# RWKV-style layer: token-shift mixing, decayed linear attention, group norm, channel mixing

A Trainium2 kernel in raw Bass, and a series of changes to it. Each change is traced through the code, then its result is given.

The kernel walks 16 blocks of two 128-token sequences, each token 512 wide, and every engine follows its own order list (`PE_ORDER`, `ACT_ORDER`, `DVE_ORDER`, `POOL_ORDER`, `SP_ORDER`) once per step from -2 to 17. `AHEAD` gives the block offset at which each stage runs, so one step holds stages of several blocks; the first and last four steps are written out and the middle runs in a `Fori` of two steps. Dense products rotate over two PSUM pairs, while the attention scores and their outputs have PSUM tensors of their own. The decayed attention is built from products over spans of 2, 4, 16 and 64 tokens, made by `chain` on the vector engine and the r stages on GpSimd. Ordering comes from semaphores, most of whose counts grow with the block number, through `Block.count`.

## The inputs

The reference program's inputs, by name, type and shape:

~~~text
x: float32 [32, 128, 512]
ctx_2048: float32 [32, 128, 512]
L0_xattn_ln1_w: float32 [512]
L0_xattn_ln1_b: float32 [512]
L0_xattn_ln2_w: float32 [512]
L0_xattn_ln2_b: float32 [512]
L0_xattn_maa_x: float32 [512]
L0_xattn_maa_w1: float32 [512, 160]
L0_xattn_maa_w2: float32 [5, 32, 512]
L0_xattn_maa_stack: float32 [5, 512]
L0_xattn_time_decay: float32 [512]
L0_xattn_decay_w1: float32 [512, 64]
L0_xattn_decay_w2: float32 [64, 512]
L0_xattn_faaaa: float32 [32, 16]
L0_xattn_Wr: float32 [512, 512]
L0_xattn_Wk: float32 [512, 512]
L0_xattn_Wv: float32 [512, 512]
L0_xattn_Wg: float32 [512, 512]
L0_xattn_Wo: float32 [512, 512]
L0_xattn_gn_w: float32 [512]
L0_xattn_gn_b: float32 [512]
L0_xattn_ffn_maa_k: float32 [512]
L0_xattn_ffn_maa_r: float32 [512]
L0_xattn_ffn_Wk: float32 [512, 512]
L0_xattn_ffn_Wr: float32 [512, 512]
L0_xattn_ffn_Wv: float32 [512, 512]
~~~

## The kernel

This version passes the check below. Parts that the changes do not touch are left out, as marked.

~~~python
from contextlib import ExitStack
import concourse.bass as bass
from concourse import mybir
F32 = mybir.dt.float32
ALU = mybir.AluOpType
ACT = mybir.ActivationFunctionType
AX = mybir.AxisListType
P = 128
E = 512
G = E // P
S = 16
HG = P // S
L = 128
L1 = L + 1
BATCH = 32
NB = 2
TB = NB * L
NBLK = BATCH // NB
MAA = 32
DEC = 64
EPS = 1e-5
UNITS = NB * G
R64B, R16C, R4C, R64A, R128B, RST = 0, 64, 160, 256, 320, 384
RMW = 256
REC4, END4 = 28, (0, 4, 16, 28)
REC16, END16 = 112, (0, 16, 64, 112)
NK, NR, NBON = 25, 7, 3
LN1W, LN1B, LN2W, LN2B, MAAX, MK, MW, MV, MR, MG, TD, FAAAA, GNW, GNB, FMK, FMR = range(16)
MIXES = {"mixW": (MW, 1, 0, 0), "mixK": (MK, 0, 1, 1), "mixG": (MG, 4, 0, 2),
         "mixR": (MR, 3, 1, 3), "mixV": (MV, 2, 0, 4)}
WR, WK, WV, WG, WO, FWK, FWR, FWV = range(8)
DENSE = {"k": (WK, 1, 1), "g": (WG, 0, 2), "r": (WR, 1, 3), "v": (WV, 0, 4)}
TASKS = ["mixW", "wv", "z", "mixK", "c02_1", "mixG", "decay", "k", "yT", "g", "c1v_1", "mixR",
         "wo", "mixV", "r", "x2T", "v", "xT", "c02_0", "kk", "c1v_0", "rr", "h"]
AHEAD = {name: 1 for name in TASKS} | {
    "wv": -2, "c02_1": 0, "c1v_1": 0, "yT": -1, "wo": -1, "x2T": -1, "kk": -1, "rr": -1,
    "xT": 2, "h": 2,
    "chain1": 0, "chain1b": 0, "chain0": 1, "chain0b": 1, "rch1": 0, "rch1b": 0, "rch0": 1, "rch0b": 1,
    "ln1_stats": 2, "ln1": 2, "ln2_stats": -1, "ln2": -1, "att1": -1, "att0": 0,
    "gn_sum": -1, "gn_sub": -1, "gn_square": -1, "gn_var": -1, "gn_std": -1, "gn_rec": -1, "gn_scale": -1,
    "x": 2, "out": -2, "x2": -1, "vtm1": 0, "vtm0": 1, "bon1": 0, "bon0": 1}
PE_ORDER = ["mixW", "V7", "wv.0", "A0", "wv.1", "z", "V0", "mixK", "c02_1", "A1", "mixG", "V1", "decay",
            "A2", "k.0", "k.1", "yT", "V2", "g.0", "g.1", "c1v_1", "A3", "mixR", "wo.0", "V3", "wo.1",
            "mixV", "A4", "r.0", "r.1", "V4", "x2T", "A5", "v.0", "v.1", "xT", "V5", "c02_0", "A6",
            "kk.0", "kk.1", "c1v_0", "V6", "rr.0", "rr.1", "h", "A7"]
ACT_ORDER = ["att1", "E0", "gn_square", "z", "gn_std", "E1", "decay", "E2", "k", "yT", "g", "vtm1", "E3",
             "E4", "r", "x2T", "E5", "v", "xT", "E6", "att0", "kk", "vtm0", "rr", "h", "E7"]
DVE_ORDER = ["mixW", "gn_sum", "chain1", "wv", "gn_var", "mixK", "c02_1", "gn_rec", "mixG", "chain1b",
             "ln1_stats", "ln1", "g", "c1v_1", "mixR", "wo", "ln2_stats", "mixV", "ln2", "chain0",
             "x2T", "c02_0", "xT", "chain0b", "c1v_0"]
POOL_ORDER = ["mixW", "gn_sub", "rch1", "wv", "mixK", "gn_scale", "mixG", "c02_1", "rch1b", "ln1_stats",
              "yT", "bon1", "mixR", "ln2_stats", "mixV", "rch0", "c02_0", "rch0b", "bon0"]
SP_ORDER = ["x", "M1", "M2", "out", "x2", "M3", "M4", "M5", "M6", "M7", "M0"]
class Block:
    def __init__(self, reg, mul, off):
        self.reg, self.mul, self.off = reg, mul, off
    def plus(self, n):
        return Block(self.reg, self.mul, self.off + n)
    def index(self):
        return self.off if self.reg is None else self.reg * self.mul + self.off
    def count(self, per, more):
        c = self.off * per + more
        return c if self.reg is None else self.reg * (self.mul * per) + c
    def past(self, per, more):
        return self.reg is not None or self.off * per + more > 0
def build(nc, A):
    ctx = ExitStack()
    with ctx:
        def sb(name, shape, dt=F32):
            return ctx.enter_context(nc.sbuf_tensor(name, shape, dt))
        def sem(name):
            return ctx.enter_context(nc.semaphore(name))
# ... lines 73 to 106 left out
        t2 = sb("t2", [P, G * L // 2])
        t4 = sb("t4", [P, G * L // 4])
        cu = sb("cu", [P, G * 8, 4])
        du = sb("du", [P, G * 2, 5])
# ... lines 111 to 135 left out
        pair = [ctx.enter_context(nc.psum_tensor(f"pair{p}", [P, 2, 512], F32)) for p in range(2)]
        at_ps = ctx.enter_context(nc.psum_tensor("at_ps", [P, 2, 512], F32))
        att_ps = [ctx.enter_context(nc.psum_tensor(f"att_ps{b}", [P, E], F32)) for b in range(NB)]
        (sel_in, lora_in, setup, x_in, prev1_in, prev0_in, xres_in, out_done,
         stat1, aggr1, eps1, rstd1_ready, xn_ready, prev1_put, xnT_ready, sx_ready, u_ready, h_ready,
         mix_ready, x5_ready, zt_ready, ew_ready, w_ready, k_ready, v_ready, r_ready, sg_ready,
         g_ready) = [sem(n) for n in (
            "sel_in", "lora_in", "setup", "x_in", "prev1_in", "prev0_in", "xres_in", "out_done",
            "stat1", "aggr1", "eps1", "rstd1_ready", "xn_ready", "prev1_put",
            "xnT_ready", "sx_ready", "u_ready", "h_ready", "mix_ready", "x5_ready", "zt_ready",
            "ew_ready", "w_ready", "k_ready", "v_ready", "r_ready", "sg_ready", "g_ready")]
        kchain, rchain, m0_ready, m2_ready, m1_ready, bon, vtm_ready, levels_done, at_ready, read_done = [
            sem(n) for n in ("kchain", "rchain", "m0_ready", "m2_ready", "m1_ready", "bon", "vtm_ready",
                             "levels_done", "at_ready", "read_done")]
        wts_in = [sem(f"wts_in{m}") for m in range(8)]
        s0_in = [sem(f"s0_in{q}") for q in range(4)]
        rm_in = [sem(f"rm_in{p}") for p in range(2)]
        (att_ready, gsum_ready, gmean_ready, cen_ready, sq_ready, gvar_ready, gstd_ready, grs_ready, yn_ready,
         yT_ready, attg_ready, x2_ready, stat2, aggr2, eps2, rstd2_ready, xn2_ready, prev0_put,
         xn2T_ready, sx2_ready, xk_ready, xr_ready, relu_ready, kk_ready, rr_ready, y_ready,
         fin_ready) = [sem(n) for n in (
            "att_ready", "gsum_ready", "gmean_ready", "cen_ready", "sq_ready", "gvar_ready", "gstd_ready",
            "grs_ready", "yn_ready", "yT_ready", "attg_ready", "x2_ready", "stat2", "aggr2", "eps2",
            "rstd2_ready", "xn2_ready", "prev0_put", "xn2T_ready", "sx2_ready", "xk_ready",
            "xr_ready", "relu_ready", "kk_ready", "rr_ready", "y_ready", "fin_ready")]
        done = {name: sem(f"{name}_done") for name in TASKS}
        freed = {
# ... lines 163 to 168 left out
        for b in range(NB):
            freed[f"c02_{b}"] = [(m2_ready, 2, b + 1)]
            freed[f"c1v_{b}"] = [(m1_ready, 2, b + 1), (vtm_ready, 2, b + 1)]
        for name, (_, _, _, turn_) in MIXES.items():
            freed[name] = [(mix_ready, 5, turn_ + 1)]
        def bank(name, step):
            return pair[(step * len(TASKS) + TASKS.index(name)) % 2]
        def ran(name, step):
            return 0 <= step + AHEAD[name] < NBLK
        def readers_before(name, step, at_):
            t, back = TASKS.index(name), 0
            while True:
                t -= 2
                if t < 0:
                    t, back = t + len(TASKS), back + 1
                    if step - back < -2:
                        return []
                if ran(TASKS[t], step - back):
                    break
            return [(semaphore, at_.plus(AHEAD[TASKS[t]] - back).count(per, more))
                    for semaphore, per, more in freed[TASKS[t]]]
        def units(step):
            return step >= 0 and step < NBLK
        def run(eng, one_step):
            for i in (-2, -1, 0, 1):
                one_step(i, Block(None, 0, i))
            with eng.Fori(1, (NBLK - 2) // 2) as j:
                for r in range(2):
                    one_step(2 + r, Block(j, 2, r))
            for i in range(NBLK - 2, NBLK + 2):
                one_step(i, Block(None, 0, i))
        block = ctx.enter_context(nc.Block())
        @block.sync
        def _(sp):
            for dst, src in ((vecs[:, :, :], A["vecs"]), (ident[:, :], A["ident"]),
                             (headall[:, :], A["headall"]), (maa1[:, :, :], A["maa1"])):
                sp.dma_start(dst, src).then_inc(sel_in, 16)
            def load_x(blk):
                if blk.past(1, 0):
                    sp.wait_ge(done["h"], blk.count(1, 0))
                sp.dma_start(xt, A["x"][blk.index()]).then_inc(x_in, 16)
                if blk.past(1, 0):
                    sp.wait_ge(prev1_put, blk.count(1, 0))
                sp.dma_start(prev1[:, :, :], A["prev"][blk.index(), 1]).then_inc(prev1_in, 16)
            def mask(blk, n):
                b, g, p = n // G, n % G, n % 2
                if blk.past(UNITS, n - 1):
                    sp.wait_ge(levels_done, blk.count(UNITS, n - 1))
                sp.dma_start(s0[n % 4][:, :], A["s0"][blk.index(), n]).then_inc(s0_in[n % 4], 16)
                sp.wait_ge(rchain, blk.count(2 * NR, NR * (b + 1)))
                for h in range(HG):
                    sp.dma_start(rm[p][S * h:S * (h + 1), h, :], rst[S * h:S * (h + 1), b, g, 0:RMW])\
                      .then_inc(rm_in[p], 16)
            def step(i, at_):
                for name in SP_ORDER:
                    if name == "x":
                        if i == -2:
                            load_x(at_.plus(2))
                            for dst, src in ((maa2a[:, :], A["maa2a"]), (dec1[:, :, :], A["dec1"]),
                                             (table[0:DEC, :], A["dec2"]), (table[P - MAA:P, :], A["maa2b"])):
                                sp.dma_start(dst, src).then_inc(lora_in, 16)
                            for m in (WK, WG, WR, WV, WO, FWK, FWR, FWV):
                                sp.dma_start(wts[:, m, :, :], A["wts"][m]).then_inc(wts_in[m], 16)
                            sp.wait_ge(setup, 14)
                        elif units(i + 2):
                            load_x(at_.plus(2))
                    elif name == "out" and 0 <= i - 2 < NBLK:
                        blk = at_.plus(-2)
                        sp.wait_ge(fin_ready, blk.count(1, 1))
                        sp.dma_start(A["out"][blk.index()], yo.rearrange("p (b e) -> p b e", b=NB))\
                          .then_inc(out_done, 16)
                    elif name == "x2" and units(i - 1):
                        blk = at_.plus(-1)
                        sp.dma_start(x2[:, :, :], A["x"][blk.index()]).then_inc(xres_in, 16)
                        if blk.past(1, 0):
                            sp.wait_ge(prev0_put, blk.count(1, 0))
                        sp.dma_start(prev0[:, :, :], A["prev"][blk.index(), 0]).then_inc(prev0_in, 16)
                    elif name == "M0" and units(i + 1):
                        mask(at_.plus(1), 0)
                    elif name[0] == "M" and name != "M0" and units(i):
                        mask(at_, int(name[1:]))
            run(sp, step)
            sp.wait_ge(out_done, 16 * NBLK)
        @block.gpsimd
        def _(gp):
            gp.memset(half[:, :], -0.5).then_inc(setup, 1)
            gp.memset(one[:, :], 1.0).then_inc(setup, 1)
            for p in range(2):
                gp.memset(rm[p][:, :, :], 0.0).then_inc(setup, 1)
            for b in range(NB):
                gp.memset(kc4[b][:, :, :], 0.0).then_inc(setup, 1)
            gp.wait_ge(setup, 14)
            def rsqrt(semaphore_in, blk, mean_var, eps_sem, out, out_sem):
                gp.wait_ge(semaphore_in, blk.count(2, 2))
                gp.tensor_tensor(out[:, :], mean_var[:, :, 1], epsc[:, :], ALU.add).then_inc(eps_sem, 1)
                gp.wait_ge(eps_sem, blk.count(1, 1))
                gp.tensor_tensor(out[:, :], out[:, :], half[:, :], ALU.pow).then_inc(out_sem, 1)
            def r_leaves(blk, b):
# ... lines 267 to 273 left out
                gp.wait_ge(rchain, blk.count(first[0], first[1] + 1))
                if blk.past(UNITS, 4 * (b + 1) - UNITS):
                    gp.wait_ge(read_done, blk.count(UNITS, 4 * (b + 1) - UNITS))
                gp.tensor_tensor(rst[:, b, :, R4C:R64A].rearrange("p g (n t) -> p g n t", t=12),
                                 rb.rearrange("p g (n t) -> p g n t", t=16)[:, :, :, 4:16],
# ... lines 279 to 306 left out
            def stage(name, i, at_):
                a = c = at_.plus(AHEAD[name])
                p = (i + AHEAD[name]) % 2
                if name == "ln1_stats":
                    rsqrt(aggr1, a, mv1, eps1, rstd1, rstd1_ready)
                elif name in MIXES:
                    _, _, q, turn_ = MIXES[name]
                    gp.wait_ge(mix_ready, a.count(5, turn_ + 1))
                    t = x5[q][:, :, :].rearrange("p g (b t) -> p (g b) t", b=NB)
                    gp.tensor_tensor(t, t, xnT[:, :, :, 1:L1].rearrange("p g b t -> p (g b) t"),
# ... lines 317 to 337 left out
                elif name == "gn_sub":
                    gp.wait_ge(gmean_ready, c.count(1, 1))
                    if c.past(1, 0):
                        gp.wait_ge(done["wv"], c.count(1, 0))
                    gp.tensor_tensor(cen[:, :, :].rearrange("p b (h d) -> p (b h) d", d=S),
# ... lines 343 to 350 left out
                elif name == "yT":
                    gp.wait_ge(yT_ready, c.count(1, 1))
                    gp.wait_ge(g_ready, c.count(1, 1))
                    gp.tensor_tensor(yT[:, :, :], yT[:, :, :], gT[p][:, :, :],
                                     ALU.mult).then_inc(attg_ready, 1)
                elif name == "ln2_stats":
                    rsqrt(aggr2, c, mv2, eps2, rstd2, rstd2_ready)
                elif name == "wv":
                    gp.wait_ge(y_ready, c.count(1, 1))
                    gp.tensor_tensor(yo, yo, x2[:, :, :].rearrange("p b e -> p (b e)"),
                                     ALU.add).then_inc(fin_ready, 1)
            def step(i, at_):
                for name in POOL_ORDER:
                    if ran(name, i):
                        stage(name, i, at_)
            run(gp, step)
        @block.vector
        def _(ve):
            ve.memset(epsc[:, :], EPS).then_inc(setup, 1)
            ve.memset(du[:, :, 0], 1.0).then_inc(setup, 1)
            for q in range(2):
                ve.memset(at_ps[:, q, :], 0.0).then_inc(setup, 1)
            ve.wait_ge(sel_in, 16 * 4)
            for g in range(G):
                ve.tensor_scalar(hu[:, g, :], headall[:, :], vecs[:, FAAAA, g:g + 1], None, ALU.mult)\
                  .then_inc(setup, 1)
            def chain(blk, b, late):
                def turn_(m):
                    return blk.count(2 * NK, NK * b + m)
                kb, rb, wb = kT[:, b, :, :], rT[:, b, :, :], w[:, b, :, :]
                k2, r2, w2 = [x.rearrange("p g (f q) -> p (g f) q", q=2) for x in (kb, rb, wb)]
                k4, r4 = [x.rearrange("p g (f q) -> p (g f) q", q=4) for x in (kb, rb)]
                t2p = t2[:, :].rearrange("p (f q) -> p f q", q=2)
                if not late:
                    ve.wait_ge(k_ready, blk.count(1, 1))
                    ve.wait_ge(w_ready, blk.count(1, 1))
                    ve.wait_ge(r_ready, blk.count(1, 1))
                    if blk.past(UNITS, 4 * (b + 1) - UNITS):
                        ve.wait_ge(read_done, blk.count(UNITS, 4 * (b + 1) - UNITS))
                    ve.tensor_tensor(bonv[:, b, :, :], rb, kb, ALU.mult).then_inc(kchain, 1)
                    if blk.past(2 * NBON, NBON * b):
                        ve.wait_ge(bon, blk.count(2 * NBON, NBON * b))
                    ve.tensor_tensor(p1[:, :], r2[:, :, 1], k2[:, :, 0], ALU.mult).then_inc(kchain, 1)
                    if blk.past(2 * NR, NR * b):
                        ve.wait_ge(rchain, blk.count(2 * NR, NR * b))
                    ve.tensor_tensor(t2[:, :], w2[:, :, 0], w2[:, :, 1], ALU.mult).then_inc(kchain, 1)
                    ve.wait_ge(kchain, turn_(2))
                    ve.tensor_tensor(k2[:, :, 0], k2[:, :, 0], w2[:, :, 1], ALU.mult).then_inc(kchain, 1)
                    ve.tensor_tensor(r2[:, :, 1], r2[:, :, 1], w2[:, :, 0], ALU.mult).then_inc(kchain, 1)
                    ve.wait_ge(kchain, turn_(5))
                    ve.tensor_tensor(p2[:, :].rearrange("p (f i j) -> p f i j", i=2, j=2),
                                     r4[:, :, 2:4].unsqueeze(3).broadcast_to([P, G * 32, 2, 2]),
                                     k4[:, :, 0:2].unsqueeze(2).broadcast_to([P, G * 32, 2, 2]), ALU.mult)\
                      .then_inc(kchain, 1)
                    return
                t4p = t4[:, :].rearrange("p (n l) -> p n l", l=4)
                t2n = t2[:, :].rearrange("p (n l q) -> p n l q", l=4, q=2)
                rec = kc4[b][:, :, :].rearrange("p g (n t) -> p (g n) t", t=REC4)
                kn = kb.rearrange("p g (n l q) -> p (g n) l q", l=4, q=4)
                rec16 = kc16[b][:, :, :].rearrange("p g (n t) -> p (g n) t", t=REC16)
                kc = kb.rearrange("p g (n t) -> p (g n) t", t=64)
                cuc = cu[:, :, 3].rearrange("p (n l) -> p n l", l=4)
                n4, n16 = G * 8, G * 2
                ve.wait_ge(kchain, turn_(3))
                ve.tensor_tensor(t4[:, :], t2p[:, :, 0], t2p[:, :, 1], ALU.mult).then_inc(kchain, 1)
                ve.wait_ge(kchain, turn_(6))
                ve.tensor_tensor(k4[:, :, 0:2], k4[:, :, 0:2], t2p[:, :, 1:2].broadcast_to([P, G * 32, 2]),
                                 ALU.mult).then_inc(kchain, 1)
                ve.wait_ge(kchain, turn_(8))
                ve.tensor_copy(
                               bass.AP(kc4[b], 0, [[G * 8 * REC4, P], [REC4, n4], [12, 3], [1, 4]]),
                               kn[:, :, 0:3, :]).then_inc(kchain, 1)
                ve.tensor_tensor(cu[:, :, 0], t2n[:, :, 0, 0], t2n[:, :, 0, 1], ALU.mult).then_inc(kchain, 1)
                ve.tensor_tensor(cu[:, :, 1], t4p[:, :, 0], t4p[:, :, 1], ALU.mult).then_inc(kchain, 1)
                ve.tensor_tensor(rec[:, :, 8:12], kn[:, :, 0, :], t4p[:, :, 1:2].broadcast_to([P, n4, 4]),
                                 ALU.mult).then_inc(kchain, 1)
                ve.wait_ge(kchain, turn_(11))
                ve.tensor_tensor(cu[:, :, 2], cu[:, :, 1], t4p[:, :, 2], ALU.mult).then_inc(kchain, 1)
                ve.wait_ge(kchain, turn_(12))
                ve.tensor_tensor(rec[:, :, 16:24], rec[:, :, 8:16], t4p[:, :, 2:3].broadcast_to([P, n4, 8]),
                                 ALU.mult).then_inc(kchain, 1)
                ve.wait_ge(kchain, turn_(13))
                ve.tensor_tensor(cu[:, :, 3], cu[:, :, 2], t4p[:, :, 3], ALU.mult).then_inc(kchain, 1)
                ve.wait_ge(kchain, turn_(14))
                ve.tensor_tensor(kb.rearrange("p g (n t) -> p (g n) t", t=16)[:, :, 0:12], rec[:, :, 16:28],
                                 t4p[:, :, 3:4].broadcast_to([P, n4, 12]), ALU.mult).then_inc(kchain, 1)
                ve.wait_ge(kchain, turn_(15))
                ve.tensor_tensor(du[:, :, 2], cuc[:, :, 0], cuc[:, :, 1], ALU.mult).then_inc(kchain, 1)
                ve.wait_ge(kchain, turn_(16))
                ve.tensor_copy(bass.AP(kc16[b], 0, [[G * 2 * REC16, P], [REC16, n16], [48, 3], [1, 16]]),
                               kc[:, :, 0:48].rearrange("p n (l t) -> p n l t", t=16)).then_inc(kchain, 1)
                ve.wait_ge(kchain, turn_(17))
                ve.tensor_tensor(du[:, :, 3], du[:, :, 2], cuc[:, :, 2], ALU.mult).then_inc(kchain, 1)
                ve.tensor_tensor(rec16[:, :, 32:48], kc[:, :, 0:16], cuc[:, :, 1:2].broadcast_to([P, n16, 16]),
                                 ALU.mult).then_inc(kchain, 1)
                ve.tensor_copy(du[:, :, 1], cuc[:, :, 0]).then_inc(kchain, 1)
                ve.wait_ge(kchain, turn_(20))
                ve.tensor_tensor(rec16[:, :, 64:96], rec16[:, :, 32:64],
                                 cuc[:, :, 2:3].broadcast_to([P, n16, 32]), ALU.mult).then_inc(kchain, 1)
                ve.tensor_tensor(du[:, :, 4], du[:, :, 3], cuc[:, :, 3], ALU.mult).then_inc(kchain, 1)
                ve.wait_ge(kchain, turn_(22))
                ve.tensor_tensor(k64[b][:, :, 0:48],
                                 rec16.rearrange("p (g c) t -> p g c t", c=2)[:, :, 0, 64:112],
# ... lines 454 to 456 left out
            def stats(source, blk, bs, stat_sem, mv, aggr_sem):
                for b in range(NB):
                    ve.bn_stats(bs[:, b, :], source[:, b, :]).then_inc(stat_sem, 1)
                ve.wait_ge(stat_sem, blk.count(2, 2))
                ve.memset(carry[:, :], 0.0)
                for b in range(NB):
                    ve.bn_aggr(mv[:, b, :], bs[:, b, :]).then_inc(aggr_sem, 1)
            def normalize(dst, source, mv, rstd, semaphore):
                for b in range(NB):
                    ve.tensor_scalar(dst[:, b, :], source[:, b, :], mv[:, b, 0:1], rstd[:, b:b + 1],
                                     ALU.subtract, ALU.mult).then_inc(semaphore, 1)
            def seqs(x, g):
                return x[:, g, :].rearrange("p (b t) -> p b t", b=NB)
            def stage(name, i, at_):
# ... lines 471 to 479 left out
                elif name == "xT":
# ... lines 481 to 491 left out
                    last.then_inc(u_ready, 1)
                elif name in MIXES:
                    vec, _, q, _ = MIXES[name]
                    ve.wait_ge(done[name], a.count(1, 1))
                    for g in range(G):
# ... lines 497 to 509 left out
                                     vT[:, b, :, :].rearrange("p g t -> p (g t)"), ALU.mult)\
                      .then_inc(m0_ready, 1)
                    v4 = vT[:, b, :, :].rearrange("p g (f q) -> p (g f) q", q=4)
                    ve.tensor_tensor(p2[:, :].rearrange("p (f i j) -> p f i j", i=2, j=2),
                                     ps[:, 1, :].rearrange("p (f i j) -> p f i j", i=2, j=2),
                                     v4[:, :, 0:2].unsqueeze(2).broadcast_to([P, G * 32, 2, 2]), ALU.mult)\
                      .then_inc(m2_ready, 1)
                elif name in ("c1v_0", "c1v_1"):
                    b = int(name[-1])
                    ve.wait_ge(done[name], a.count(1, 1))
                    ve.tensor_tensor(p1[:, :], ps[:, 0, 0:G * L // 2],
                                     vT[:, b, :, :].rearrange("p g (f q) -> p (g f) q", q=2)[:, :, 0],
                                     ALU.mult).then_inc(m1_ready, 1)
                elif name == "g":
                    ve.wait_ge(sg_ready, a.count(1, 1))
                    if a.past(1, -1):
                        ve.wait_ge(attg_ready, a.count(1, -1))
                    ve.tensor_tensor(gT[p][:, :, :].rearrange("p g t -> p (g t)"),
                                     ps[:, :, :].rearrange("p a n -> p (a n)"),
                                     sg[:, :, :].rearrange("p g t -> p (g t)"),
                                     ALU.mult).then_inc(g_ready, 1)
                elif name == "gn_sum":
                    ve.wait_ge(att_ready, c.count(2, 2))
                    ve.tensor_reduce(gsum[:, :], axn[:, 0:NB * E].rearrange("p (h d) -> p h d", d=S),
                                     AX.X, ALU.add).then_inc(gsum_ready, 1)
                    ve.wait_ge(gsum_ready, c.count(1, 1))
                    ve.tensor_scalar(gsum[:, :], gsum[:, :], 1.0 / S, None, ALU.mult)\
                      .then_inc(gmean_ready, 1)
                elif name == "gn_var":
                    ve.wait_ge(sq_ready, c.count(1, 1))
                    ve.tensor_reduce(gvar[:, :], sq.rearrange("p (h d) -> p h d", d=S), AX.X,
                                     ALU.add).then_inc(gvar_ready, 1)
# ... lines 542 to 556 left out
                elif name == "x2T":
                    ve.wait_ge(prev0_put, c.count(1, 1))
                    ve.wait_ge(xn2T_ready, c.count(1, 1))
                    if c.past(16, 0):
                        ve.wait_ge(out_done, c.count(16, 0))
                    ve.tensor_tensor(sx2[:, :, :].rearrange("p g (b t) -> p (g b) t", b=NB),
# ... lines 563 to 581 left out
            def step(i, at_):
                for name in DVE_ORDER:
                    if ran(name, i):
                        stage(name, i, at_)
            run(ve, step)
        @block.scalar
        def _(ac):
            ac.wait_ge(sel_in, 16 * 4)
            ac.wait_ge(setup, 14)
            def flat(x):
                return x[:, :, :].rearrange("p g t -> p (g t)")
            def transposed(ps, dst, scale, bias, semaphore, shifted):
                for g in range(G):
                    o = dst[:, g, :, 1:L1] if shifted else dst[:, g, :].rearrange("p (b t) -> p b t", b=NB)
                    last = ac.activation(
                        o, ps[:, g // 2, TB * (g % 2):TB * (g % 2 + 1)].rearrange("p (b t) -> p b t", b=NB),
                        ACT.Identity, bias=vecs[:, bias, g:g + 1], scale=vecs[:, scale, g:g + 1])
                last.then_inc(semaphore, 1)
            def leave(ps, dst, semaphore, function=ACT.Copy):
                ac.activation(dst, ps[:, :, :].rearrange("p a n -> p (a n)"), function)\
                  .then_inc(semaphore, 1)
            def by_batch(ps, dst, semaphore):
                ac.activation(dst[:, :, :, :].rearrange("p b g t -> p g b t"),
                              ps[:, :, :].rearrange("p a (g b t) -> p (a g) b t", g=2, b=NB), ACT.Copy)\
                  .then_inc(semaphore, 1)
            def evict(at_, n):
                ac.wait_ge(levels_done, at_.count(UNITS, n + 1))
                if at_.past(UNITS, n):
                    ac.wait_ge(read_done, at_.count(UNITS, n))
                ac.activation(at[:, :, :].rearrange("p h (a t) -> p a h t", a=2),
                              at_ps[:, :, :].rearrange("p a (h t) -> p a h t", h=HG), ACT.Copy)\
                  .then_inc(at_ready, 1)
            def stage(name, i, at_):
# ... lines 615 to 619 left out
                if name == "xT":
                    if a.past(5, 0):
                        ac.wait_ge(x5_ready, a.count(5, 0))
                    ac.wait_ge(prev1_in, a.count(16, 16))
# ... lines 624 to 630 left out
                elif name == "decay":
                    if a.past(2 * NK, 0):
                        ac.wait_ge(kchain, a.plus(-1).count(2 * NK, NK + 5))
                    for g in range(G):
# ... lines 635 to 641 left out
                elif name == "k":
                    if a.past(2 * NK, 0):
                        ac.wait_ge(kchain, a.count(2 * NK, 0))
                    by_batch(ps, kT, k_ready)
# ... lines 646 to 655 left out
                elif name in ("vtm0", "vtm1"):
# ... lines 657 to 659 left out
                    if a.past(UNITS, 4 * (b + 1) - UNITS):
                        ac.wait_ge(read_done, a.count(UNITS, 4 * (b + 1) - UNITS))
                    ac.activation(vtm[b][:, :], bank(task, i)[:, 1, :], ACT.Copy).then_inc(vtm_ready, 1)
                elif name in ("att0", "att1"):
                    b = int(name[-1])
                    ac.wait_ge(read_done, a.count(UNITS, 4 * (b + 1)))
                    if a.past(1, 0):
                        ac.wait_ge(xr_ready, a.count(1, 0))
# ... lines 668 to 687 left out
            def step(i, at_):
                for name in ACT_ORDER:
                    if name[0] == "E":
                        if units(i):
                            evict(at_, int(name[1:]))
                    elif ran(name, i):
                        stage(name, i, at_)
            run(ac, step)
        @block.tensor
        def _(pe):
            pe.wait_ge(sel_in, 16 * 4)
            pe.wait_ge(setup, 14)
            def levels(at_, n):
                b, g, p = n // G, n % G, n % 2
                if g == 0:
                    pe.wait_ge(kchain, at_.count(2 * NK, NK * (b + 1)))
                pe.wait_ge(rm_in[p], at_.count(16 * HG * UNITS // 2, 16 * HG * (n // 2 + 1)))
                if at_.past(UNITS, n):
                    pe.wait_ge(at_ready, at_.count(UNITS, n))
                out = [at_ps[:, q, :].rearrange("p (h t) -> p h t", h=HG) for q in range(2)]
                r4, r16 = R4C, R16C
# ... lines 709 to 729 left out
            def read_out(at_, n):
# ... lines 731 to 733 left out
                if g == 0:
                    pe.wait_ge(vtm_ready, at_.count(2, b + 1))
                    pe.wait_ge(bon, at_.count(2 * NBON, NBON * (b + 1)))
                    pe.wait_ge(rchain, at_.count(2 * NR, NR * (b + 1)))
                    if at_.past(2, b - 1):
                        pe.wait_ge(att_ready, at_.count(2, b - 1))
                pe.wait_ge(s0_in[n % 4], at_.count(32, 16 * (n // 4 + 1)))
                pe.matmul(o[:, cols], rst[:, b, g, R64A:RST], s0[n % 4][:, :], start=(g == 0), stop=False,
                          skip_group_check=True)
                pe.matmul(o[:, cols], bonv[:, b, g, :], ident[:, :], start=False, stop=False,
                          skip_group_check=True)
                pe.wait_ge(at_ready, at_.count(UNITS, n + 1))
                for h in range(HG):
                    d = slice(g * P + h * S, g * P + (h + 1) * S)
                    last = pe.matmul(o[:, d], at[:, h, :], vtm[b][:, d], start=False,
                                     stop=(g == G - 1), skip_group_check=True)
                last.then_inc(read_done, 1)
            def columns(ps, m, source, part):
                for g in (2 * part, 2 * part + 1):
                    for k in range(G):
                        last = pe.matmul(ps[:, g // 2, TB * (g % 2):TB * (g % 2 + 1)],
                                         wts[:, m, k, g * P:(g + 1) * P], source[:, k, :],
                                         start=(k == 0), stop=(k == G - 1))
                return last
            def rows(ps, m, source, b):
                for k in range(G):
                    last = pe.matmul(ps[:, b, :], source[:, k, b * L:(b + 1) * L], wts[:, m, k, :],
                                     start=(k == 0), stop=(k == G - 1))
                return last
            def turn(ps, source):
                for g in range(G):
                    for b in range(NB):
                        n = TB * (g % 2) + b * L
                        last = pe.transpose(ps[:, g // 2, n:n + L], source(g, b), ident[:, :])
                return last
            def stage(name, i, at_, part):
# ... lines 770 to 773 left out
                        pe.wait_ge(semaphore, value)
                ps = bank(name, i)
                parts = 2 if name in ("k", "g", "r", "v", "wo", "kk", "rr", "wv") else 1
                if name == "xT":
                    pe.wait_ge(xn_ready, a.count(2, 2))
                    last = turn(ps, lambda g, b: xt[:, b, g * P:(g + 1) * P])
                elif name == "h":
                    pe.wait_ge(u_ready, a.count(1, 1))
                    for q, (to, lo) in enumerate(((slice(0, P), 0), (slice(P - MAA, P), P))):
                        for k in range(G):
                            last = pe.matmul(ps[to, q, 0:TB], maa1[:, k, lo:lo + (to.stop - to.start)], ut[:, k, :],
                                             start=(k == 0), stop=(k == G - 1))
                elif name in MIXES:
                    m = MIXES[name][1]
                    if i == -1 and name == "mixW":
                        pe.wait_ge(lora_in, 16 * 4)
                    pe.wait_ge(h_ready, a.count(1, 1))
                    lo = MAA * m if m < 4 else P - MAA
                    for g in range(G):
                        rows_ = maa2a if m < 4 else table
                        src = h1 if m < 4 else hz
                        last = pe.matmul(ps[:, g // 2, TB * (g % 2):TB * (g % 2 + 1)],
                                         rows_[lo:lo + MAA, g * P:(g + 1) * P], src[lo:lo + MAA, :],
                                         start=True, stop=True)
                elif name == "z":
                    pe.wait_ge(x5_ready, a.count(5, 1))
                    for k in range(G):
                        last = pe.matmul(ps[0:DEC, 0, 0:TB], dec1[:, k, :], x5[0][:, k, :],
                                         start=(k == 0), stop=(k == G - 1))
                elif name == "decay":
                    pe.wait_ge(zt_ready, a.count(1, 1))
# ... lines 805 to 807 left out
                elif name in DENSE:
                    m, q, turn_ = DENSE[name]
                    if i == -1 and part == 0:
                        pe.wait_ge(wts_in[m], 16)
                    pe.wait_ge(x5_ready, a.count(5, turn_ + 1))
                    last = columns(ps, m, x5[q], part)
                elif name in ("c02_0", "c02_1"):
# ... lines 815 to 829 left out
                elif name == "wo":
                    if i == 1 and part == 0:
                        pe.wait_ge(wts_in[WO], 16)
                    pe.wait_ge(attg_ready, c.count(1, 1))
                    last = rows(ps, WO, yT, part)
                elif name == "x2T":
# ... lines 836 to 869 left out
def kernel(**inputs):
# ... lines 871 to 875 left out
    def tiles(m):
        return m.reshape(G, P, m.shape[1]).transpose(1, 0, 2)
# ... lines 878 to 901 left out
    A = {k[3:]: nc.dram_tensor(k, v.shape, F32, kind="ExternalInput").ap() for k, v in arrays.items()}
    out = nc.dram_tensor("out_0", (NBLK, L, NB, E), F32, kind="ExternalOutput")
# ... lines 904 to 909 left out
~~~

## The check

Each version is built for the chip and then run in the instruction-level simulator with its race detector on. The run must end, and the outputs must be finite and agree with the reference within bounds. A version can fail by a data race (a PSUM bank conflict among them), a semaphore race, a deadlock, NaN or inf, wrong values, a read of memory that it has not written, or a refusal by the build. The simulator fills memory that was never written with NaN and refuses most reads of bytes that still belong to an earlier tile.

## Change 1, to the kernel above

~~~diff
--- before.py
+++ after.py
@@ -26,7 +26,7 @@
 REC16, END16 = 112, (0, 16, 64, 112)
 NK, NR, NBON = 25, 7, 3
 LN1W, LN1B, LN2W, LN2B, MAAX, MK, MW, MV, MR, MG, TD, FAAAA, GNW, GNB, FMK, FMR = range(16)
-MIXES = {"mixW": (MW, 1, 0, 0), "mixK": (MK, 0, 1, 1), "mixG": (MG, 4, 0, 2),
+MIXES = {"mixW": (MW, 1, 0, 0), "mixK": (MK, 0, 1, 1), "mixG": (MG, 2, 0, 2),
          "mixR": (MR, 3, 1, 3), "mixV": (MV, 2, 0, 4)}
 WR, WK, WV, WG, WO, FWK, FWR, FWV = range(8)
 DENSE = {"k": (WK, 1, 1), "g": (WG, 0, 2), "r": (WR, 1, 3), "v": (WV, 0, 4)}
~~~

The change sets the second field of the `mixG` entry in `MIXES`, which the PE's stage reads as `m`, from 4 to 2. Two things are to be checked: whether the rows of `maa2a` and `h1` selected by `m` hold the operands that `mixG` needs, and whether the waits on `lora_in` and `h_ready` cover the buffers that `mixG` now reads.

In the PE's stage `m` picks both operands: `lo = MAA * m if m < 4 else P - MAA`, with `maa2a` and `h1` below 4, and `table` and `hz` at 4. The `h` stage fills five groups of 32: columns 0 to 127 of `maa1` give four groups on partitions 0 to 127, and columns 128 to 159 give the fifth on partitions 96 to 127 of the second bank. In the kernel the five mixes take 1, 0, 4, 3 and 2, each group once. With 2, `mixG` multiplies rows 64 to 95 of `maa2a` by rows 64 to 95 of `h1`. Those are exactly the operands of `mixV`, while the fifth group and `maa2b` in `table` go unused. `mixG` still carries `MG`, so its mix holds the wrong correction, and `DENSE["g"]` feeds `x5[0]` to `WG`.

`lora_in` at 64 counts all four loads, `maa2a` among them, and `mixW` reads `h1` behind the same `h_ready` wait. The buffers are ready, so the run ends without a race; the gate, and with it the output, has wrong values.

Verdict: it gives wrong values.

Result: the version gave wrong values.

~~~text
output 0 (32, 128, 512): relative error 8.535e-02 (under 2e-2 is asked for); farthest at (26, 18, 54): -1.3938632011413574 for -0.7357203364372253
~~~

## Change 2, to the kernel above

~~~diff
--- before.py
+++ after.py
@@ -522,8 +522,6 @@
                                      ALU.mult).then_inc(m1_ready, 1)
                 elif name == "g":
                     ve.wait_ge(sg_ready, a.count(1, 1))
-                    if a.past(1, -1):
-                        ve.wait_ge(attg_ready, a.count(1, -1))
                     ve.tensor_tensor(gT[p][:, :, :].rearrange("p g t -> p (g t)"),
                                      ps[:, :, :].rearrange("p a n -> p (a n)"),
                                      sg[:, :, :].rearrange("p g t -> p (g t)"),
~~~

The change removes the vector engine's wait on `attg_ready` before the `g` stage writes `gT[p]`. Two things are to be checked: whether the `yT` multiply on GpSimd has finished reading `gT[p]` for the block two earlier before that write, and whether the chain of waits leading to `sg_ready` orders the write after that multiply.

GpSimd's `yT` stage multiplies `yT` by `gT[p]` and ends in `.then_inc(attg_ready, 1)`. It runs with `AHEAD` -1, and `g` with `AHEAD` 1. At step 1 the vector engine writes `gT[0]` for block 2 while GpSimd reads `gT[0]` for block 0. The removed wait asked `attg_ready` for `a.count(1, -1)`, which is 1 here: the end of exactly that read.

What is left in the stage before the write is `sg_ready` at 3. It follows the PE's `g` columns, which wait for `x5_ready` at `a.count(5, turn_ + 1)`, 13 for block 2. That concerns GpSimd's `mixG`, which stands before `yT` in `POOL_ORDER`. On the scalar engine `g` follows `yT`, but its `yT` only lets GpSimd's multiply start, through `yT_ready`. The PE's own wait on `attg_ready` sits in `wo`, behind `g.1` in `PE_ORDER`.

So the chain to `sg_ready` can complete while the multiply is still reading. The write to `gT[0]` by one engine and the read by another are unordered: a data race, from block 2 onward.

Verdict: it fails with a data race.

Result: the version failed with a data race.

~~~text
RaceCondition: Single-core race (core 0)
WRITE(gT0) without proper synchronization with prior op READ(gT0) which is Pool instruction #74, but this WRITE is only synchronized with Pool instructions through #73.
Prior Instruction I-950 :  PL TensorTensor wait:S[g_ready]>=1 out=[dt.float32@yT_set:[[1024, 128], [1, 1024]]] in=[dt.float32@yT_set:[[1024, 128], [1, 1024]], dt.float32@gT0_set:[[1024, 128], [1, 1024]]] op=AluOpType.mult  update:S[attg_ready]++1
Current Instruction I-1738 : DVE TensorTensor wait:S[sg_ready]>=3 out=[dt.float32@gT0_set:[[1024, 128], [1, 1024]]] in=[dt.float32@pair0_set:[[1024, 128], [1, 1024]], dt.float32@x50_set:[[1024, 128], [1, 1024]]] op=AluOpType.mult  update:S[g_ready]++1
~~~

## Change 3, to the kernel above

~~~diff
--- before.py
+++ after.py
@@ -214,6 +214,8 @@
                 b, g, p = n // G, n % G, n % 2
                 if blk.past(UNITS, n - 1):
                     sp.wait_ge(levels_done, blk.count(UNITS, n - 1))
+                if blk.past(UNITS, n - 3):
+                    sp.wait_ge(read_done, blk.count(UNITS, n - 3))
                 sp.dma_start(s0[n % 4][:, :], A["s0"][blk.index(), n]).then_inc(s0_in[n % 4], 16)
                 sp.wait_ge(rchain, blk.count(2 * NR, NR * (b + 1)))
                 for h in range(HG):
@@ -226,10 +228,10 @@
                             load_x(at_.plus(2))
                             for dst, src in ((maa2a[:, :], A["maa2a"]), (dec1[:, :, :], A["dec1"]),
                                              (table[0:DEC, :], A["dec2"]), (table[P - MAA:P, :], A["maa2b"])):
-                                sp.dma_start(dst, src).then_inc(lora_in, 16)
+                                sp.dma_start(dst, src).then_inc(sel_in, 16)
                             for m in (WK, WG, WR, WV, WO, FWK, FWR, FWV):
                                 sp.dma_start(wts[:, m, :, :], A["wts"][m]).then_inc(wts_in[m], 16)
-                            sp.wait_ge(setup, 14)
+                            sp.wait_ge(setup, 13)
                         elif units(i + 2):
                             load_x(at_.plus(2))
                     elif name == "out" and 0 <= i - 2 < NBLK:
@@ -239,6 +241,8 @@
                           .then_inc(out_done, 16)
                     elif name == "x2" and units(i - 1):
                         blk = at_.plus(-1)
+                        if blk.past(1, 0):
+                            sp.wait_ge(fin_ready, blk.count(1, 0))
                         sp.dma_start(x2[:, :, :], A["x"][blk.index()]).then_inc(xres_in, 16)
                         if blk.past(1, 0):
                             sp.wait_ge(prev0_put, blk.count(1, 0))
~~~

The change adds `read_done` and `fin_ready` waits before the `s0` and `x2` loads, moves four setup loads from `lora_in` to `sel_in`, and lowers the sync engine's `setup` wait to 13. Two things are to be checked: whether `lora_in` still reaches the count that `mixW` awaits, and whether `sel_in` at 64 still implies that `vecs`, `ident`, `headall` and `maa1` have landed.

The PE still has `pe.wait_ge(lora_in, 16 * 4)` before the first `mixW`, at step -1. The four loads that raised `lora_in` to 64 now raise `sel_in`, so that wait would never pass. It is a real fault, but it lies behind `xT` and `h` of block 0 and behind the PE's own opening wait on `sel_in`.

The vector, scalar and tensor functions each wait for `sel_in` at `16 * 4` before their first step. The sync engine issues `vecs`, `ident`, `headall` and `maa1`, then block 0's `load_x`, whose waits are skipped since `past` finds 0, then the four moved loads. Eight DMAs worth 128 are in flight on one semaphore. The Trainium skill's DMA page says up to 16 engines post their shares independently, and that in-flight DMAs sharing a semaphore can fill each other's count. The scalar engine's wait at 64 can pass on shares of `maa2a` or `table` with `vecs` incomplete: a semaphore race.

`setup` totals 14, so 13 leaves one write uncovered; it needs `hu` products that themselves follow the `sel_in` wait. The added `read_done` and `fin_ready` waits do not touch this.

Verdict: it fails with a semaphore race.

Result: the version failed with a semaphore race.

~~~text
SemaphoreRace: Activation (I-2737) waits for semaphore $100 sel_in >= 64, which can be met by SP (I-52) (incremented it to 16), SP (I-53) (incremented it to 32), SP (I-54) (incremented it to 48), SP (I-55) (incremented it to 64) and also by SP (I-58) (incremented it to 80), SP (I-59) (incremented it to 96), SP (I-60) (incremented it to 112), SP (I-61) (incremented it to 128): on hardware the wait may pass after either.
~~~
